# A change to a kernel

A Trainium2 kernel in Tile for eight cores. Each change is traced through the code before it is run; then its result is given, and at the end why.

## The kernel

This version passes the check below. Lines that stand in the diff are not repeated here, as marked.

~~~python
# ... lines 1 to 3 stand in the diff
import concourse.tile as tile
BF = mybir.dt.bfloat16
F32 = mybir.dt.float32
ACTF = mybir.ActivationFunctionType
ALU = mybir.AluOpType
AX = mybir.AxisListType
ENG = mybir.EngineType
NST = 16
def input_shard_spec():
    return {"x": (("core_a", "core_b", "hbm"), None, None, None)}
def host_tables():
    ident = np.eye(128, dtype=np.float32)
    permf = np.zeros((128, 128), np.float32)
    for c in range(8):
        for gg in range(2):
            for pr in range(8):
                permf[pr * 16 + (2 * c + gg + 1) % 16, c * 16 + gg * 8 + pr] = 1
    permb = np.zeros((128, 128), np.float32)
    for w in range(2):
        for s in range(4):
            for gg in range(2):
                for pr in range(8):
                    permb[w * 64 + s * 16 + gg * 8 + pr, s * 32 + pr * 4 + 2 * w + gg] = 1
    p = np.arange(128)
    lo_r = ((p & 7) < 4).astype(np.float32)
    lo_c = (((p >> 3) & 1) == 0).astype(np.float32)
    w1 = (p >= 64)
    msk = np.stack([lo_r, 1 - lo_r, np.where(w1, lo_c, 1), np.where(w1, 1 - lo_c, 1)], 1).astype(np.float32)
    permr = np.zeros((128, 128), np.float32)
    for w in range(2):
        for s in range(4):
# ... lines 35 to 41 stand in the diff
    out = outs[0][:, :, :, :]
    g1, b1 = ins["L0_conv_g1"], ins["L0_conv_b1"]
    w_qkv, b_qkv = ins["L0_conv_w_qkv"], ins["L0_conv_b_qkv"]
    rel_pos = ins["L0_conv_rel_pos"]
    w_proj, b_proj = ins["L0_conv_w_proj"], ins["L0_conv_b_proj"]
# ... lines 47 to 343 stand in the diff
~~~

## The check

Each version is built for the chip and then run in the instruction-level simulator with its race detector on. The run must end, and the outputs must be finite and agree with the reference within bounds. A version can fail by a data race, a semaphore race, a deadlock, NaN or inf, wrong values, a read of memory that it has not written, or a refusal by the build. The simulator fills memory that was never written with NaN and refuses most reads of bytes that still belong to an earlier tile. Tile gives a tile its slot at its first write; tiles of one tag take their slots in the order in which the code first writes them, while other ready work may be reordered; a deadlock over slots is found when the kernel is built.

## Change 1, to the kernel above

~~~diff
--- before.py
+++ after.py
@@ -1,3 +1,5 @@
+from contextlib import ExitStack
+import ml_dtypes
 import numpy as np
 from concourse import mybir, bass
 from concourse.libnrt import PhysicalAddress, get_dma_mask_from_physical, logical_to_physical_core_id
@@ -35,7 +37,7 @@
             for gg in range(2):
                 for pr in range(8):
                     permr[(7 - 4 * gg - s) * 8 + 7 - pr, w * 64 + s * 16 + gg * 8 + pr] = 1
-    return np.concatenate([ident, permf, permb, permr, msk], 1)
+    return np.concatenate([ident, permf, permb, permr], 1).astype(ml_dtypes.bfloat16), msk
 def kernel(tc, ins, outs):
     nc = tc.nc
     x = ins["x"][:, :, :, :]
@@ -47,297 +49,351 @@
     g2, b2 = ins["L0_conv_g2"], ins["L0_conv_b2"]
     w_m1, b_m1 = ins["L0_conv_w_mlp1"], ins["L0_conv_b_mlp1"]
     w_m2, b_m2 = ins["L0_conv_w_mlp2"], ins["L0_conv_b_mlp2"]
-    from contextlib import ExitStack
     with ExitStack() as es:
         es.enter_context(nc.allow_non_contiguous_dma(reason="small parameter vectors"))
         es.enter_context(nc.allow_low_precision("bf16 activations"))
+        es.enter_context(tc.manual_schedule())
         pers = es.enter_context(tc.tile_pool(name="pers", bufs=1))
         dpool = es.enter_context(tc.tile_pool(name="dram", bufs=1, space=bass.MemoryType.DRAM))
+        wk = es.enter_context(tc.tile_pool(name="wk", bufs=2))
         land = [dpool.tile([7, 128, 768], BF, name=f"land{i}") for i in range(NST)]
-        xt = []
+        xt = [pers.tile([128, 768], BF, name=f"x{i}") for i in range(NST)]
         def rows(i):
             b, r = divmod(i, 8)
             if r < 7:
                 return [(0, 128, b, 8 * r + 4, 8)]
             return [(0, 64, b, 60, 4), (64, 64, b, 0, 4)]
         def load(i):
-            t = pers.tile([128, 768], BF, name=f"x{i}")
             for p0, n, b, r0, nr in rows(i):
-                nc.sync.dma_start(out=t[p0:p0 + n, :], in_=x[b, r0:r0 + nr, :, :].rearrange("r (g s) c -> (r g) (s c)", s=4))
-            xt.append(t)
+                nc.sync.dma_start(out=xt[i][p0:p0 + n, :], in_=x[b, r0:r0 + nr, :, :].rearrange("r (g s) c -> (r g) (s c)", s=4))
+        perm_h, msk_h = host_tables()
+        perm_d = nc.inline_tensor(perm_h, name="host_tables_0")
+        msk_d = nc.inline_tensor(msk_h, name="host_tables_1")
+        one_d = nc.inline_tensor(np.ones((1, NST * 1024), ml_dtypes.bfloat16), name="host_tables_2")
+        perms = pers.tile([128, 512], BF, name="perms")
+        wq = pers.tile([96, 2, 576], BF, name="wq")
+        vecs = pers.tile([96, 4, 2], BF, name="vecs")
+        bq = pers.tile([96, 6], BF, name="bq")
+        wp = pers.tile([97, 2, 192], BF, name="wp")
+        bpr = pers.tile([1, 192], BF, name="bpr")
+        msk = pers.tile([128, 4], F32, name="msk")
+        relr = pers.tile([64, 6, 120], BF, name="relr")
+        w1 = pers.tile([96, 2, 768], BF, name="w1")
+        bm1 = pers.tile([128, 6], BF, name="bm1")
+        w2 = pers.tile([128, 6, 192], BF, name="w2")
+        b2bc = pers.tile([128, 192], BF, name="b2bc")
+        aTa = pers.tile([97, NST, 2, 512], BF, name="aTa")
+        aT = [aTa[:, i] for i in range(NST)]
+        def half(v):
+            return v[:].rearrange("(a p) -> p a", p=96)
         load(0)
-        tab_d = nc.inline_tensor(host_tables(), name="host_tables_0")
-        tab = pers.tile([128, 516], F32, name="tab")
-        nc.scalar.dma_start(out=tab[:], in_=tab_d[:, :])
-        wq = pers.tile([96, 2, 576], BF, name="wq")
         nc.scalar.dma_start(out=wq[:], in_=w_qkv[:, :].rearrange("(a p) n -> p a n", p=96))
-        vecs = pers.tile([96, 4, 2], BF, name="vecs")
-        for k, v in enumerate((g1, b1, g2, b2)):
-            nc.scalar.dma_start(out=vecs[:, k, :], in_=v[:].rearrange("(a p) -> p a", p=96))
-        bq = pers.tile([96, 6], BF, name="bq")
-        nc.scalar.dma_start(out=bq[:], in_=b_qkv[:].rearrange("(a p) -> p a", p=96))
-        wp = pers.tile([97, 2, 192], BF, name="wp")
-        nc.scalar.dma_start(out=wp[0:96, :, :], in_=w_proj[:, :].rearrange("(a p) n -> p a n", p=96))
-        bpr = pers.tile([1, 192], BF, name="bpr")
-        nc.scalar.dma_start(out=bpr[:], in_=b_proj[:].unsqueeze(0))
+        nc.scalar.dma_start(out=vecs[:, 0, :], in_=half(g1))
+        nc.scalar.dma_start(out=vecs[:, 1, :], in_=half(b1))
+        nc.scalar.dma_start(out=bq[:], in_=half(b_qkv))
+        nc.sync.dma_start(out=perms[:], in_=perm_d[:, :])
         load(1)
-        relr = pers.tile([64, 6, 120], BF, name="relr")
         rp = rel_pos[:, :, :]
         for cj in range(8):
             src = bass.AP(rp.tensor, rp.offset + cj, [[15, 8], [225, 6], [1, 113]])
-            nc.gpsimd.dma_start(out=relr[8 * cj:8 * cj + 8, :, 0:113], in_=src)
+            nc.sync.dma_start(out=relr[8 * cj:8 * cj + 8, :, 0:113], in_=src)
         load(2)
+        nc.sync.dma_start(out=msk[:], in_=msk_d[:, :])
         load(3)
-        w1 = pers.tile([96, 2, 768], BF, name="w1")
-        nc.sync.dma_start(out=w1[:], in_=w_m1[:, :].rearrange("(a p) n -> p a n", p=96))
-        bm1 = pers.tile([128, 6], BF, name="bm1")
-        nc.sync.dma_start(out=bm1[:], in_=b_m1[:].rearrange("(a p) -> p a", p=128))
-        w2 = pers.tile([128, 6, 192], BF, name="w2")
-        nc.sync.dma_start(out=w2[:], in_=w_m2[:, :].rearrange("(a p) n -> p a n", p=128))
-        b2bc = pers.tile([128, 192], BF, name="b2bc")
-        nc.sync.dma_start(out=b2bc[:], in_=b_m2[:].partition_broadcast(128))
+        nc.sync.dma_start(out=wp[0:96, :, :], in_=w_proj[:, :].rearrange("(a p) n -> p a n", p=96))
+        nc.sync.dma_start(out=bpr[:], in_=b_proj[:].unsqueeze(0))
+        nc.sync.dma_start(out=aTa[96:97, :, :, :], in_=one_d[:, :].rearrange("p (i a n) -> p i a n", i=NST, a=2))
         for i in range(4, NST):
             load(i)
-        perms = pers.tile([128, 512], BF, name="perms")
-        nc.vector.tensor_copy(perms[:], tab[:, 0:512])
+        nc.sync.dma_start(out=vecs[:, 2, :], in_=half(g2))
+        nc.sync.dma_start(out=vecs[:, 3, :], in_=half(b2))
+        nc.sync.dma_start(out=w1[:], in_=w_m1[:, :].rearrange("(a p) n -> p a n", p=96))
+        nc.sync.dma_start(out=bm1[:], in_=b_m1[:].rearrange("(a p) -> p a", p=128))
+        nc.sync.dma_start(out=w2[:], in_=w_m2[:, :].rearrange("(a p) n -> p a n", p=128))
+        nc.sync.dma_start(out=b2bc[:], in_=b_m2[:].partition_broadcast(128))
         ident, permf, permb, permr = (perms[:, 128 * k:128 * k + 128] for k in range(4))
         vecf = pers.tile([96, 4, 2], F32, name="vecf")
-        nc.vector.tensor_copy(vecf[:], vecs[:])
         wqs = pers.tile([96, 2, 576], BF, name="wqs")
         w1s = pers.tile([96, 2, 768], BF, name="w1s")
-        for a in range(2):
-            nc.vector.tensor_scalar(wqs[:, a, :], wq[:, a, :], vecf[:, 0, a:a + 1], None, ALU.mult)
         qkb = pers.tile([96, 6], F32, name="qkb")
         bm1f = pers.tile([128, 6], F32, name="bm1f")
         bvb = pers.tile([96, 2], BF, name="bvb")
-        with tc.tile_pool(name="ps0", bufs=1, space=bass.MemoryType.PSUM) as ps0:
-            pq = ps0.tile([96, 6], F32, name="pq")
+        mhalf = pers.tile([128, 4], F32, name="mhalf")
+        nc.gpsimd.memset(mhalf[:], -0.5)
+        EB = [pers.tile([128, 3, 4, 2, 64], BF, name=f"eb{k}") for k in range(2)]
+        NV = 3
+        V = [pers.tile([128, 4, 6, 33], BF, name=f"v{i}") for i in range(NV)]
+        for v in V:
+            nc.gpsimd.memset(v[:, :, :, 32:33], 1.0)
+        zr = pers.tile([128, NST, 24], F32, name="zr")
+        ot = [pers.tile([128, 768], BF, name=f"o{i}") for i in range(NST)]
+        S = {}
+        def setup_qkv(ps):
+            nc.vector.tensor_copy(vecf[:, 0:2, :], vecs[:, 0:2, :])
+            for a in range(2):
+                nc.vector.tensor_scalar(wqs[:, a, :], wq[:, a, :], vecf[:, 0, a:a + 1], None, ALU.mult)
+            pq = ps.tile([96, 6], F32, name="pq", tag="mm", bufs=3)
             for m in range(6):
                 for a in range(2):
                     nc.tensor.matmul(pq[:, m:m + 1], wq[:, a, 96 * m:96 * m + 96], vecs[:, 1, a:a + 1], start=(a == 0), stop=(a == 1))
             nc.vector.tensor_tensor(qkb[:], pq[:], bq[:], ALU.add)
-            nc.vector.tensor_copy(bvb[:], qkb[:, 4:6])
-            pb = ps0.tile([1, 192], F32, name="pb")
-            for a in range(2):
-                nc.tensor.matmul(pb[:], bvb[:, a:a + 1], wp[0:96, a, :], start=(a == 0), stop=(a == 1))
-            bo = pers.tile([1, 192], F32, name="bo")
-            nc.vector.tensor_tensor(bo[:], pb[:], bpr[:], ALU.add)
-            boh = pers.tile([1, 2, 192], BF, name="boh")
-            nc.vector.tensor_copy(boh[:, 0, :], bo[:])
-            nc.vector.tensor_tensor(boh[:, 1, :], bo[:], boh[:, 0, :], ALU.subtract)
-            nc.vector.tensor_copy(wp[96:97, :, :], boh[:])
-            for a in range(2):
-                nc.vector.tensor_scalar(w1s[:, a, :], w1[:, a, :], vecf[:, 2, a:a + 1], None, ALU.mult)
-            pm = ps0.tile([128, 6], F32, name="pm")
-            for m in range(6):
-                for a in range(2):
-                    nc.tensor.matmul(pm[:, m:m + 1], w1[:, a, 128 * m:128 * m + 128], vecs[:, 3, a:a + 1], start=(a == 0), stop=(a == 1))
-            nc.vector.tensor_tensor(bm1f[:], pm[:], bm1[:], ALU.add)
-        EB = [pers.tile([128, 3, 4, 2, 64], BF, name=f"eb{k}") for k in range(2)]
-        e0 = pers.tile([128, 6, 64], BF, name="e0")
-        e1 = pers.tile([128, 6, 64], BF, name="e1")
-        f0 = pers.tile([128, 6, 64], BF, name="f0")
-        f1 = pers.tile([128, 6, 64], BF, name="f1")
-        with tc.tile_pool(name="psr", bufs=1, space=bass.MemoryType.PSUM) as psr:
-            relj = psr.tile([128, 6, 128], F32, name="relj")
+        def setup_bias(ps):
+            relj = ps.tile([128, 6, 128], F32, name="relj", tag="sc", bufs=1)
             for k in range(3):
                 nc.tensor.matmul(relj[:, 2 * k:2 * k + 2, 0:113], permr[0:64, :], relr[:, 2 * k:2 * k + 2, 0:113], start=True, stop=True)
+            e0, e1, f0, f1 = (wk.tile([128, 6, 64], BF, name=f"e{k}", tag=f"e{k}", bufs=1) for k in range(4))
             for h in range(6):
                 for s in range(4):
                     nc.scalar.activation(e0[:, h, s * 16:s * 16 + 16].rearrange("p (g r) -> p g r", g=2),
                                          relj[:, h, 0:120].rearrange("p (r k) -> p r k", k=15)[:, :, s:8:4].rearrange("p r g -> p g r"), ACTF.Exp)
-        def mask_cols(dst, src):
-            d = dst[:].rearrange("p h (s a r) -> p (h s) a r", a=2, r=8)
-            s_ = src[:].rearrange("p h (s a r) -> p (h s) a r", a=2, r=8)
-            for v in range(2):
-                nc.vector.tensor_scalar(d[:, :, v, :], s_[:, :, v, :], tab[:, 514 + v:515 + v], None, ALU.mult)
-        def mask_rows(dst, src):
-            d = dst[:].rearrange("p h (q a r) -> p (h q) a r", a=2, r=4)
-            s_ = src[:].rearrange("p h (q a r) -> p (h q) a r", a=2, r=4)
-            for v in range(2):
-                nc.vector.tensor_scalar(d[:, :, v, :], s_[:, :, v, :], tab[:, 512 + v:513 + v], None, ALU.mult)
-        mask_cols(e1, e0)
-        mask_rows(f0, e0)
-        mask_rows(f1, e1)
-        for k, (lo, hi) in enumerate(((e0, e1), (f0, f1))):
-            for t in range(4):
-                srcT = hi if t == 3 else lo
-                nc.vector.tensor_copy(EB[k][:, :, t, :, :], srcT[:].rearrange("p (b a) i -> p a b i", b=2))
-        NV = 3
-        V = [pers.tile([128, 4, 6, 33], BF, name=f"v{i}") for i in range(NV)]
-        for v in V:
-            nc.vector.memset(v[:, :, :, 32:33], 1.0)
-        aT = [pers.tile([97, 2, 512], BF, name=f"at{i}") for i in range(NST)]
-        for a in aT:
-            nc.vector.memset(a[96:97, :, :], 1.0)
-        zr = pers.tile([128, NST, 24], F32, name="zr")
-        ot = [pers.tile([128, 768], BF, name=f"o{i}") for i in range(NST)]
-        wk = es.enter_context(tc.tile_pool(name="wk", bufs=2))
-        ps = es.enter_context(tc.tile_pool(name="ps", bufs=1, space=bass.MemoryType.PSUM))
-        def layernorm(src, name):
-            st = wk.tile([128, 4, 6], F32, name=f"st_{name}", tag="st", bufs=3)
-            mv = wk.tile([128, 4, 2], F32, name=f"mv_{name}", tag="mv", bufs=3)
-            rs = wk.tile([128, 4], F32, name=f"rs_{name}", tag="rs", bufs=3)
-            xn = wk.tile([128, 4, 192], BF, name=f"xn_{name}", tag="xn", bufs=3)
+            cols = "p h (s a r) -> p (h s) a r"
+            rws = "p h (s a r) -> p (h s) a r"
+            for dst, src, r, col in ((e1, e0, 8, 2), (f0, e0, 4, 0), (f1, e1, 4, 0)):
+                d = dst[:].rearrange("p h (q a r) -> p (h q) a r", a=2, r=r)
+                s_ = src[:].rearrange("p h (q a r) -> p (h q) a r", a=2, r=r)
+                for v in range(2):
+                    nc.gpsimd.tensor_scalar(d[:, :, v, :], s_[:, :, v, :], msk[:, col + v:col + v + 1], None, ALU.mult)
+            for k, (lo, hi) in enumerate(((e0, e1), (f0, f1))):
+                for t in range(4):
+                    srcT = hi if t == 3 else lo
+                    nc.gpsimd.tensor_copy(EB[k][:, :, t, :, :], srcT[:].rearrange("p (b a) i -> p a b i", b=2))
+        def setup_proj(ps):
+            nc.vector.tensor_copy(bvb[:], qkb[:, 4:6])
+            pb = ps.tile([1, 192], F32, name="pb", tag="mm", bufs=3)
+            for a in range(2):
+                nc.tensor.matmul(pb[:], bvb[:, a:a + 1], wp[0:96, a, :], start=(a == 0), stop=(a == 1))
+            bo = wk.tile([1, 192], F32, name="bo", tag="bo", bufs=1)
+            nc.vector.tensor_tensor(bo[:], pb[:], bpr[:], ALU.add)
+            boh = wk.tile([1, 2, 192], BF, name="boh", tag="boh", bufs=1)
+            nc.vector.tensor_copy(boh[:, 0, :], bo[:])
+            nc.vector.tensor_tensor(boh[:, 1, :], bo[:], boh[:, 0, :], ALU.subtract)
+            nc.vector.tensor_copy(wp[96:97, :, :], boh[:])
+        def setup_mlp(ps):
+            nc.vector.tensor_copy(vecf[:, 2:4, :], vecs[:, 2:4, :])
+            for a in range(2):
+                nc.gpsimd.tensor_scalar(w1s[:, a, :], w1[:, a, :], vecf[:, 2, a:a + 1], None, ALU.mult)
+            pm = ps.tile([128, 6], F32, name="pm", tag="mm", bufs=3)
+            for m in range(6):
+                for a in range(2):
+                    nc.tensor.matmul(pm[:, m:m + 1], w1[:, a, 128 * m:128 * m + 128], vecs[:, 3, a:a + 1], start=(a == 0), stop=(a == 1))
+            nc.vector.tensor_tensor(bm1f[:], pm[:], bm1[:], ALU.add)
+        def ln_stats(key, src):
+            st = wk.tile([128, 4, 6], F32, name="st", tag="st")
+            mv = wk.tile([128, 4, 2], F32, name="mv", tag="mv")
+            ve = wk.tile([128, 4], F32, name="ve", tag="ve")
+            rs = wk.tile([128, 4], F32, name="rs", tag="rs")
+            nm = wk.tile([128, 4], F32, name="nm", tag="nm")
+            nb = wk.tile([128, 4], F32, name="nb", tag="nb")
             for s in range(4):
                 nc.vector.bn_stats(st[:, s, :], src[:, s, :])
             for s in range(4):
                 nc.vector.bn_aggr(mv[:, s, :], st[:, s, :])
-            ve = wk.tile([128, 4], F32, name=f"ve_{name}", tag="ve", bufs=3)
             nc.gpsimd.tensor_scalar(ve[:], mv[:, :, 1], 1e-5, None, ALU.add)
             nc.gpsimd.tensor_tensor(rs[:], ve[:], mhalf[:], ALU.pow)
+            nc.gpsimd.tensor_scalar(nm[:], mv[:, :, 0], -1.0, None, ALU.mult)
+            nc.gpsimd.tensor_tensor(nb[:], nm[:], rs[:], ALU.mult)
+            S[key] = (src, mv, rs, nb)
+        def ln_apply(key, on_act):
+            src, mv, rs, nb = S.pop(key)
+            xn = wk.tile([128, 4, 192], BF, name="xn", tag="xn")
             for s in range(4):
-                nc.vector.tensor_scalar(xn[:, s, :], src[:, s, :], mv[:, s, 0:1], rs[:, s:s + 1], ALU.subtract, ALU.mult)
-            return xn
-        mhalf = pers.tile([128, 4], F32, name="mhalf")
-        nc.gpsimd.memset(mhalf[:], -0.5)
-        st_ = {}
-        def stage_a(i):
-            xs = xt[i][:].rearrange("p (s c) -> p s c", s=4)
-            xn = layernorm(xs, "a")
-            pt = ps.tile([96, 2, 512], BF, name="pt", tag="pt", bufs=1)
-            for a in range(2):
-                pv = pt[:, a, :].rearrange("p (c s q) -> p c s q", c=8, s=4)
-                for s in range(4):
-                    nc.tensor.transpose(pv[:, :, s, :], xn[:, s, 96 * a:96 * a + 96], permf)
-            hT = wk.tile([96, 2, 512], BF, name="hT", tag="hT")
-            nc.vector.tensor_copy(hT[:], pt[:])
-            qk = wk.tile([96, 4, 512], BF, name="qk", tag="qk")
-            for m in range(4):
-                pm_ = ps.tile([96, 512], F32, name="pqk", tag="mm", bufs=4)
-                for a in range(2):
-                    nc.tensor.matmul(pm_[:], wqs[:, a, 96 * m:96 * m + 96], hT[:, a, :], start=(a == 0), stop=(a == 1))
-                if m % 2 == 0:
-                    nc.scalar.activation(qk[:, m, :], pm_[:], ACTF.Identity, bias=qkb[:, m:m + 1])
+                if s >= 4 - on_act:
+                    nc.scalar.activation(xn[:, s, :], src[:, s, :], ACTF.Identity, bias=nb[:, s:s + 1], scale=rs[:, s:s + 1])
                 else:
-                    nc.vector.tensor_scalar(qk[:, m, :], pm_[:], qkb[:, m:m + 1], None, ALU.add)
-            v = V[i % NV]
-            for th in range(2):
-                pv_ = ps.tile([128, 2, 192], F32, name="pv", tag="mm", bufs=4)
-                for tt in range(2):
-                    t = 2 * th + tt
+                    nc.vector.tensor_scalar(xn[:, s, :], src[:, s, :], mv[:, s, 0:1], rs[:, s:s + 1], ALU.subtract, ALU.mult)
+            S[key] = xn
+        def xs_of(i):
+            return xt[i][:].rearrange("p (s c) -> p s c", s=4)
+        with tc.tile_pool(name="psa", bufs=1, space=bass.MemoryType.PSUM) as ps:
+            def a_fwd(i):
+                xn = S.pop(("a", i))
+                pt = ps.tile([96, 2, 512], BF, name="pt", tag="pt", bufs=2)
+                for a in range(2):
+                    pv = pt[:, a, :].rearrange("p (c s q) -> p c s q", c=8, s=4)
+                    for s in range(4):
+                        nc.tensor.transpose(pv[:, :, s, :], xn[:, s, 96 * a:96 * a + 96], permf)
+                hT = wk.tile([96, 2, 512], BF, name="hT", tag="hT")
+                nc.vector.tensor_copy(hT[:], pt[:])
+                S["h", i] = hT
+            def a_qkv(i):
+                hT = S.pop(("h", i))
+                qk = wk.tile([96, 4, 512], BF, name="qk", tag="qk")
+                for m in (0, 2, 1, 3):
+                    pm_ = ps.tile([96, 512], F32, name="pqk", tag="mm", bufs=3)
                     for a in range(2):
-                        nc.tensor.matmul(pv_[:, tt, :], hT[:, a, 128 * t:128 * t + 128], wqs[:, a, 384:576], start=(a == 0), stop=(a == 1))
-                dst = v[:, 2 * th:2 * th + 2, :, 0:32]
-                src = pv_[:].rearrange("p t (h d) -> p t h d", h=6)
-                nc.scalar.activation(dst, src, ACTF.Copy)
-            st_[i] = (qk, v)
-        def stage_b(i):
-            qk, v = st_[i]
-            sc = ps.tile([128, 3, 4, 2, 64], F32, name="sc", tag="sc", bufs=1)
-            for t in range(4):
-                for hb in range(2):
-                    for hh in range(3):
-                        for w in range(2):
-                            c0 = (2 * t + w) * 64
-                            nc.tensor.matmul(sc[64 * w:64 * w + 64, hh, t, hb, :],
-                                             qk[32 * hh:32 * hh + 32, 2 + hb, c0:c0 + 64],
-                                             qk[32 * hh:32 * hh + 32, hb, c0:c0 + 64], start=True, stop=True,
-                                             tile_position=(32 * hh, 64 * w))
-            pe = wk.tile([128, 3, 4, 2, 64], BF, name="pe", tag="pe")
-            nc.scalar.activation(pe[:], sc[:], ACTF.Exp, scale=float(32 ** -0.5))
-            pp = wk.tile([128, 3, 4, 2, 64], BF, name="pp", tag="pp")
-            nc.vector.tensor_tensor(pp[:], pe[:], EB[1 if i % 8 == 7 else 0][:], ALU.mult)
-            st_[i] = (v, pp)
-        def stage_c(i):
-            v, pp = st_.pop(i)
-            po = [ps.tile([128, 2, 6, 33], F32, name=f"po{k}", tag="mm", bufs=4) for k in range(2)]
-            for ph in range(2):
-                for tt in range(2):
-                    for h in range(6):
-                        hb, hh = divmod(h, 3)
-                        for w in range(2):
-                            k = w ^ ph
-                            t = 2 * k + tt
-                            nc.tensor.matmul(po[k][64 * w:64 * w + 64, tt, h, :],
-                                             pp[64 * w:64 * w + 64, hh, t, hb, :],
-                                             v[64 * w:64 * w + 64, t, h, :], start=True, stop=True,
-                                             tile_position=(64 * w, 64 * w))
-            at = wk.tile([128, 4, 192], BF, name="atk", tag="atk")
-            for k in range(2):
-                z = zr[:, i, 12 * k:12 * k + 12]
-                nc.vector.reciprocal(z, po[k][:, :, :, 32])
-                zz = z.rearrange("p (t h) -> p t h", t=2)
-                nc.vector.tensor_tensor(at[:, 2 * k:2 * k + 2, :].rearrange("p t (h d) -> p t h d", h=6),
-                                        po[k][:, :, :, 0:32], zz.unsqueeze(3).to_broadcast([128, 2, 6, 32]), ALU.mult)
-            pt = ps.tile([96, 2, 512], BF, name="pt", tag="pt", bufs=1)
-            for a in range(2):
-                pv = pt[:, a, :].rearrange("p (q g) -> p q g", g=16)
+                        nc.tensor.matmul(pm_[:], wqs[:, a, 96 * m:96 * m + 96], hT[:, a, :], start=(a == 0), stop=(a == 1))
+                    if m != 2:
+                        nc.scalar.activation(qk[:, m, :], pm_[:], ACTF.Identity, bias=qkb[:, m:m + 1])
+                    else:
+                        nc.vector.tensor_scalar(qk[:, m, :], pm_[:], qkb[:, m:m + 1], None, ALU.add)
+                v = V[i % NV]
+                for th in range(2):
+                    pv_ = ps.tile([128, 2, 192], F32, name="pv", tag="mm", bufs=3)
+                    for tt in range(2):
+                        t = 2 * th + tt
+                        for a in range(2):
+                            nc.tensor.matmul(pv_[:, tt, :], hT[:, a, 128 * t:128 * t + 128], wqs[:, a, 384:576], start=(a == 0), stop=(a == 1))
+                    nc.scalar.activation(v[:, 2 * th:2 * th + 2, :, 0:32], pv_[:].rearrange("p t (h d) -> p t h d", h=6), ACTF.Copy)
+                S["q", i] = (qk, v)
+            def a_scores(i):
+                qk, v = S.pop(("q", i))
+                sc = ps.tile([128, 3, 4, 2, 64], F32, name="sc", tag="sc", bufs=1)
                 for t in range(4):
-                    nc.tensor.transpose(pv[:, :, 4 * t:4 * t + 4], at[:, t, 96 * a:96 * a + 96], permb)
-            d = aT[i][0:96, :, :].rearrange("p a (q g) -> p (a q) g", g=16)
-            s_ = pt[:].rearrange("p a (q g) -> p (a q) g", g=16)
-            nc.scalar.activation(d[:, :, 1:16], s_[:, :, 0:15], ACTF.Copy)
-            nc.scalar.activation(d[:, :, 0:1], s_[:, :, 15:16], ACTF.Copy)
-        for step in range(NST + 2):
-            if step >= 2:
-                stage_c(step - 2)
-            if 1 <= step <= NST:
-                stage_b(step - 1)
-            if step < NST:
-                stage_a(step)
-        def stage_d(i):
-            xs = xt[i][:].rearrange("p (s c) -> p s c", s=4)
-            xm = wk.tile([128, 4, 192], BF, name="xm", tag="xm", bufs=3)
-            for th in range(2):
-                pp_ = ps.tile([128, 2, 192], F32, name="ppr", tag="mm", bufs=4)
-                for tt in range(2):
-                    s = 2 * th + tt
+                    for hb in range(2):
+                        for hh in range(3):
+                            for w in range(2):
+                                c0 = (2 * t + w) * 64
+                                nc.tensor.matmul(sc[64 * w:64 * w + 64, hh, t, hb, :],
+                                                 qk[32 * hh:32 * hh + 32, 2 + hb, c0:c0 + 64],
+                                                 qk[32 * hh:32 * hh + 32, hb, c0:c0 + 64], start=True, stop=True,
+                                                 tile_position=(32 * hh, 64 * w))
+                pe = wk.tile([128, 3, 4, 2, 64], BF, name="pe", tag="pe")
+                nc.scalar.activation(pe[:], sc[:], ACTF.Exp, scale=float(32 ** -0.5))
+                S["s", i] = (v, pe)
+            def a_table(i):
+                v, pe = S.pop(("s", i))
+                pp = wk.tile([128, 3, 4, 2, 64], BF, name="pp", tag="pp")
+                nc.vector.tensor_tensor(pp[:], pe[:], EB[1 if i % 8 == 7 else 0][:], ALU.mult)
+                S["t", i] = (v, pp)
+            def a_pv(i):
+                v, pp = S.pop(("t", i))
+                po = [ps.tile([128, 2, 6, 33], F32, name=f"po{k}", tag="mm", bufs=3) for k in range(2)]
+                for ph in range(2):
+                    for tt in range(2):
+                        for h in range(6):
+                            hb, hh = divmod(h, 3)
+                            for w in range(2):
+                                k = w ^ ph
+                                t = 2 * k + tt
+                                nc.tensor.matmul(po[k][64 * w:64 * w + 64, tt, h, :],
+                                                 pp[64 * w:64 * w + 64, hh, t, hb, :],
+                                                 v[64 * w:64 * w + 64, t, h, :], start=True, stop=True,
+                                                 tile_position=(64 * w, 64 * w))
+                at = wk.tile([128, 4, 192], BF, name="atk", tag="atk")
+                for k in range(2):
+                    z = zr[:, i, 12 * k:12 * k + 12]
+                    nc.vector.reciprocal(z, po[k][:, :, :, 32])
+                    zz = z.rearrange("p (t h) -> p t h", t=2)
+                    nc.vector.tensor_tensor(at[:, 2 * k:2 * k + 2, :].rearrange("p t (h d) -> p t h d", h=6),
+                                            po[k][:, :, :, 0:32], zz.unsqueeze(3).to_broadcast([128, 2, 6, 32]), ALU.mult)
+                S["p", i] = at
+            def a_back(i):
+                at = S.pop(("p", i))
+                pt = ps.tile([96, 2, 512], BF, name="pt", tag="pt", bufs=2)
+                for a in range(2):
+                    pv = pt[:, a, :].rearrange("p (q g) -> p q g", g=16)
+                    for t in range(4):
+                        nc.tensor.transpose(pv[:, :, 4 * t:4 * t + 4], at[:, t, 96 * a:96 * a + 96], permb)
+                d = aT[i][0:96, :, :].rearrange("p a (q g) -> p (a q) g", g=16)
+                s_ = pt[:].rearrange("p a (q g) -> p (a q) g", g=16)
+                nc.scalar.activation(d[:, :, 1:16], s_[:, :, 0:15], ACTF.Copy)
+                nc.scalar.activation(d[:, :, 0:1], s_[:, :, 15:16], ACTF.Copy)
+            ok = lambda i: 0 <= i < NST
+            ln_stats(("a", 0), xs_of(0))
+            setup_qkv(ps)
+            for k in range(1, NST + 5):
+                if ok(k - 1):
+                    ln_apply(("a", k - 1), 2)
+                if k == 1:
+                    setup_bias(ps)
+                if ok(k - 2):
+                    a_fwd(k - 2)
+                if ok(k - 3):
+                    a_scores(k - 3)
+                if ok(k):
+                    ln_stats(("a", k), xs_of(k))
+                if ok(k - 4):
+                    a_pv(k - 4)
+                if ok(k - 5):
+                    a_back(k - 5)
+                if ok(k - 3):
+                    a_table(k - 3)
+                if ok(k - 2):
+                    a_qkv(k - 2)
+                if k == 3:
+                    setup_proj(ps)
+                if k == 5:
+                    setup_mlp(ps)
+        with tc.tile_pool(name="psb", bufs=1, space=bass.MemoryType.PSUM) as ps:
+            def b_proj(i):
+                xs = xs_of(i)
+                xm = wk.tile([128, 4, 192], BF, name="xm", tag="xm")
+                for th in range(2):
+                    pp_ = ps.tile([128, 2, 192], F32, name="ppr", tag="mm", bufs=3)
+                    for tt in range(2):
+                        s = 2 * th + tt
+                        for a in range(2):
+                            nc.tensor.matmul(pp_[:, tt, :], aT[i][:, a, 128 * s:128 * s + 128], wp[:, a, :], start=(a == 0), stop=(a == 1))
+                    nc.vector.tensor_tensor(xm[:, 2 * th:2 * th + 2, :], pp_[:], xs[:, 2 * th:2 * th + 2, :], ALU.add)
+                ln_stats(("b", i), xm)
+                xb = wk.tile([128, 4, 192], BF, name="xb", tag="xb", bufs=4)
+                nc.gpsimd.tensor_tensor(xb[:], xm[:], b2bc[:].unsqueeze(1).to_broadcast([128, 4, 192]), ALU.add)
+                S["x", i] = xb
+            def b_fwd(i):
+                xn = S.pop(("b", i))
+                pt = ps.tile([96, 2, 512], BF, name="pt", tag="pt", bufs=1)
+                for a in range(2):
+                    for s in range(4):
+                        nc.tensor.transpose(pt[:, a, 128 * s:128 * s + 128], xn[:, s, 96 * a:96 * a + 96], ident)
+                hT = wk.tile([96, 2, 512], BF, name="hT2", tag="hT")
+                nc.vector.tensor_copy(hT[:], pt[:])
+                S["h", i] = hT
+            def b_up(i):
+                hT = S.pop(("h", i))
+                gl = wk.tile([128, 6, 512], BF, name="gl", tag="gl")
+                for m in range(6):
+                    pg = ps.tile([128, 512], F32, name="pg", tag="pg", bufs=4)
                     for a in range(2):
-                        nc.tensor.matmul(pp_[:, tt, :], aT[i][:, a, 128 * s:128 * s + 128], wp[:, a, :], start=(a == 0), stop=(a == 1))
-                nc.vector.tensor_tensor(xm[:, 2 * th:2 * th + 2, :], pp_[:], xs[:, 2 * th:2 * th + 2, :], ALU.add)
-            xn = layernorm(xm, "d")
-            xb = wk.tile([128, 4, 192], BF, name="xb", tag="xb", bufs=3)
-            nc.gpsimd.tensor_tensor(xb[:], xm[:], b2bc[:].unsqueeze(1).to_broadcast([128, 4, 192]), ALU.add)
-            pt = ps.tile([96, 2, 512], BF, name="pt", tag="pt", bufs=1)
-            for a in range(2):
-                for s in range(4):
-                    nc.tensor.transpose(pt[:, a, 128 * s:128 * s + 128], xn[:, s, 96 * a:96 * a + 96], ident)
-            hT = wk.tile([96, 2, 512], BF, name="hT2", tag="hT")
-            nc.vector.tensor_copy(hT[:], pt[:])
-            st_[i] = (hT, xb)
-        def stage_e(i):
-            hT, xb = st_.pop(i)
-            gl = wk.tile([128, 6, 512], BF, name="gl", tag="gl")
-            for m in range(6):
-                pg = ps.tile([128, 512], F32, name="pg", tag="mm", bufs=4)
-                for a in range(2):
-                    nc.tensor.matmul(pg[:], w1s[:, a, 128 * m:128 * m + 128], hT[:, a, :], start=(a == 0), stop=(a == 1))
-                nc.scalar.activation(gl[:, m, :], pg[:], ACTF.Gelu, bias=bm1f[:, m:m + 1])
-            o = ot[i][:].rearrange("p (s c) -> p s c", s=4)
-            for th in range(2):
-                p2 = ps.tile([128, 2, 192], F32, name="p2", tag="mm", bufs=4)
-                for tt in range(2):
-                    s = 2 * th + tt
-                    for m in range(6):
-                        nc.tensor.matmul(p2[:, tt, :], gl[:, m, 128 * s:128 * s + 128], w2[:, m, :], start=(m == 0), stop=(m == 5))
-                nc.vector.tensor_tensor(o[:, 2 * th:2 * th + 2, :], p2[:], xb[:, 2 * th:2 * th + 2, :], ALU.add)
-        for step in range(NST + 1):
-            if step >= 1:
-                stage_e(step - 1)
-            if step < NST:
-                stage_d(step)
-        with tc.collective(replica_groups=[list(range(8))], shared_outs=[l[:] for l in land], sems=NST) as cc:
-            for arm in tc.SwitchCoreId([ENG.Pool, ENG.SP], n=256):
-                rank = arm.logical % 8
-                base = arm.logical - rank
-                ph0 = logical_to_physical_core_id(base, arm.node_id_4)
-                if rank == 0:
-                    tot = 0
-                    for r in range(1, 8):
-                        phr = logical_to_physical_core_id(base + r, arm.node_id_4)
-                        tot += get_dma_mask_from_physical(phr, ph0).bit_count()
-                    cc.wait_entry_barrier(synchronizes=[land[0][:]])
-                else:
-                    pa = PhysicalAddress.from_phys(ph0, node_id=arm.node_id_4)
-                    mask = get_dma_mask_from_physical(arm.pa.phys, ph0)
-                for i in range(NST):
-                    if rank:
-                        cc.remote_dma(land[i][rank - 1], ot[i][:], remote_sem=cc.sems[i],
-                                      pid=pa.pnc, routing_id=pa.rid, dma_engine_mask=mask)
-                    else:
-                        cc.wait_inc(cc.sems[i], tot, acquire=[land[i][:]])
-                        for p0, n, b, r0, nr in rows(i):
-                            nc.sync.dma_start(out=out[b, r0:r0 + nr, :, :].rearrange("r (g s) c -> (r g) (s c)", s=4), in_=ot[i][p0:p0 + n, :])
-                            dst = out[2:16, r0:r0 + nr, :, :].rearrange("(k b) r (g s) c -> k b (r g) (s c)", b=2, s=4)[:, b]
-                            nc.sync.dma_start(out=dst, in_=land[i][:, p0:p0 + n, :])
+                        nc.tensor.matmul(pg[:], w1s[:, a, 128 * m:128 * m + 128], hT[:, a, :], start=(a == 0), stop=(a == 1))
+                    nc.scalar.activation(gl[:, m, :], pg[:], ACTF.Gelu, bias=bm1f[:, m:m + 1])
+                S["g", i] = gl
+            def b_down(i):
+                gl, xb = S.pop(("g", i)), S.pop(("x", i))
+                o = ot[i][:].rearrange("p (s c) -> p s c", s=4)
+                for th in range(2):
+                    p2 = ps.tile([128, 2, 192], F32, name="p2", tag="mm", bufs=3)
+                    for tt in range(2):
+                        s = 2 * th + tt
+                        for m in range(6):
+                            nc.tensor.matmul(p2[:, tt, :], gl[:, m, 128 * s:128 * s + 128], w2[:, m, :], start=(m == 0), stop=(m == 5))
+                    nc.vector.tensor_tensor(o[:, 2 * th:2 * th + 2, :], p2[:], xb[:, 2 * th:2 * th + 2, :], ALU.add)
+            with tc.collective(replica_groups=[list(range(8))], shared_outs=[l[:] for l in land], sems=NST) as cc:
+                state = {"open": False}
+                def gather(send, store):
+                    for arm in tc.SwitchCoreId([ENG.Pool, ENG.SP], n=256):
+                        rank = arm.logical % 8
+                        base = arm.logical - rank
+                        ph0 = logical_to_physical_core_id(base, arm.node_id_4)
+                        if rank == 0:
+                            if not ok(store):
+                                continue
+                            i = store
+                            tot = 0
+                            for r in range(1, 8):
+                                phr = logical_to_physical_core_id(base + r, arm.node_id_4)
+                                tot += get_dma_mask_from_physical(phr, ph0).bit_count()
+                            if i == 0:
+                                cc.wait_entry_barrier(synchronizes=[land[0][:]])
+                            cc.wait_inc(cc.sems[i], tot, acquire=[land[i][:]])
+                            for p0, n, b, r0, nr in rows(i):
+                                nc.sync.dma_start(out=out[b, r0:r0 + nr, :, :].rearrange("r (g s) c -> (r g) (s c)", s=4), in_=ot[i][p0:p0 + n, :])
+                                dst = out[2:16, r0:r0 + nr, :, :].rearrange("(k b) r (g s) c -> k b (r g) (s c)", b=2, s=4)[:, b]
+                                nc.sync.dma_start(out=dst, in_=land[i][:, p0:p0 + n, :])
+                        elif ok(send):
+                            pa = PhysicalAddress.from_phys(ph0, node_id=arm.node_id_4)
+                            cc.remote_dma(land[send][rank - 1], ot[send][:], remote_sem=cc.sems[send],
+                                          pid=pa.pnc, routing_id=pa.rid,
+                                          dma_engine_mask=get_dma_mask_from_physical(arm.pa.phys, ph0))
+                for k in range(NST + 5):
+                    if ok(k - 2):
+                        b_fwd(k - 2)
+                    if ok(k - 1):
+                        ln_apply(("b", k - 1), 0)
+                    if ok(k):
+                        b_proj(k)
+                    if ok(k - 2):
+                        b_up(k - 2)
+                    if ok(k - 3):
+                        b_down(k - 3)
+                    if k >= 4:
+                        gather(k - 4, k - 5)
~~~

### Trace

1. The hunks in order.
 - Imports: `ExitStack` moves to the top and `ml_dtypes` is added.
 - `host_tables` returns bf16 permutations [128,512] and an F32 `msk` [128,4].
 - Setup: `tc.manual_schedule()` is added, `wk` opens early, loads are reordered, and `rel_pos` moves from the gpsimd queue to sync. `aTa` [97,16,2,512] replaces sixteen `at{i}`, and its ones row arrives by DMA.
 - Setup arithmetic becomes `setup_qkv`, `setup_bias`, `setup_proj` and `setup_mlp`, inside PSUM pool `psa`, tags `mm` and `sc`.
 - Layernorm splits into `ln_stats` and `ln_apply`, with new tiles `nm` and `nb`; two of four slices run on ScalarE in phase A.
 - The attention stages become seven functions driven by `k`.
 - Phase B moves to pool `psb`, with a `pg` tag.
 - The gather becomes 17 small `SwitchCoreId` blocks inside the collective.

2. Tables. The old masks were `tab[:, 512 + v]` for rows and `tab[:, 514 + v]` for columns. The new tuples give column 2 with r=8 and column 0 with r=4, reading `msk[:, col + v:col + v + 1]`. These are the same columns. A permutation of zeros and ones is exact in bf16. `perms` and `msk` are each filled by one DMA with matching dtype. Names `cols` and `rws` are unused. Closed.

3. Moved loads. HWDGE cannot cast, so does `relr` (BF) get a bf16 source? The dtype of `rel_pos` is not printed. The other inputs landed in BF tiles through sync or scalar in the passing code, which is consistent with bf16 inputs throughout, but it does not prove it for this tensor. A residual risk stays. The source's largest offset is 7 + 7·15 + 5·225 + 112 = 1349, the last element of 6·225 = 1350.

4. `relr` is written in columns 0:113, and the matmuls read 0:113. `setup_bias` reads `relj[:, h, 0:120]` as r×15, then `s:8:4`: the largest index is 7·15 + 7 = 112. No unwritten column is read. Each `relj` matmul writes two 512-byte blocks, so the k=0, 1 and 2 outputs lie at bytes 0, 1024 and 2048, none across a 2 KiB bank.

5. Row 96 of `aTa`. One DMA writes `aTa[96:97, :, :, :]` with 16·2·512 = 16384 ones, exactly the width of `one_d`. `a_back` writes `aT[i][0:96, :, :]`, and 16 column groups (1:16 and 0:1) cover everything. `b_proj` reads all 97 rows after both. In the view, a steps 512 and q steps 16 over 32, so `(a q)` merges. `wp[96:97]` is written by `setup_proj` at k=3, before `psb` opens.

6. Setup operands. `vecs` columns 0 and 1 arrive before `vecf[:, 0:2, :]` is copied; columns 2 and 3 are loaded later and copied in `setup_mlp`. `pq` reads `vecs[:, 1]`, and `pm` reads `vecs[:, 3]`. `mhalf` is set before the first `ln_stats`. GpSimd now multiplies `e*`, fills `EB` and makes `w1s`; all are SBUF. The Trainium skill's page on the GPSIMD engine bars PSUM there, and none of its new operands is in PSUM: `relj` is read by ScalarE, `pm` by VectorE. Its cores own fixed partitions and these operations stay in their own partitions.

7. PSUM totals. `psa`: `pt` [96,2,512] BF is 2048 bytes, two slots, 2 banks; `mm` is one bank, three slots, 3; `sc` is 1536 fp32 = 6144 bytes, 3. That is 8. `psb`: `mm` 3, `pt` 1, `pg` 4, again 8. The Trainium skill's page on PSUM gives eight banks, so each pool fills it exactly. `psa` closes before `psb` opens.

8. Row tiles in one bank? In `sc`, each hh spans 4·2·64 = 512 fp32, one bank, so the three row tiles use three banks. In `a_pv`, `k = w ^ ph` keeps the two row tiles in different `po` tiles within a phase, and the two phases write different quadrants of each tile. Each of these matmuls starts and stops its own group; the two-matmul groups elsewhere finish before the next group starts in their bank.

9. Phase A slots, with program order now fixed. Could a first write precede the reads that free its slot? At k=1, `ln_apply(0)` writes xn(0) and `ln_stats(1)` takes the second statistics slot. At k=2, xn(1) takes the second xn slot, `a_fwd(0)` reads xn(0), stats(2) reuses slot 0, which apply(0) read at k=1, then `a_qkv(0)` runs. At k=3, xn(2) reuses xn(0)'s slot, already read; `a_scores(0)` reads qk(0); `a_table(0)` writes pp(0). At k=10: xn(9) over xn(7), read at k=9; pe(7); po and at(6); `a_back(5)` reads at(5) while at(6) holds the other slot. at(6)'s slot came from at(4), read at k=9. pp(7) reuses pp(5), read by `a_pv(5)` at k=9. At k=20, only `a_back(15)` is left. Nothing waits on a later instruction.

10. `V[i % 3]`: `a_qkv(i)` writes at step i+2, `a_pv(i)` reads at i+4, and `a_qkv(i+3)` overwrites at i+5. Column 32 is set once by memset, and only 0:32 is rewritten. `EB` is produced at k=1 and first read at k=3. In `a_pv`, two of three `mm` slots are held, consumed by VectorE before the next `mm` user in the text; the two `pt` slots are likewise emptied within each call.

11. Layernorm on ScalarE: `scale=rs`, `bias=nb`, with nb = (−mean)·rs, gives (x − mean)·rs, the same formula. Both are written by GpSimd first. In phase B `on_act` is 0, so nb is written and not read; this leaves no missing reader to hold the slot.

12. Phase B slots. At k=0, `b_proj(0)`. At k=3: `b_fwd(1)` reads xn(1), apply(2) writes xn(2), `b_proj(3)` takes xb slot 3, `b_up(1)` writes gl(1), `b_down(0)` reads gl(0) and xb(0). At k=4, xb(4) reuses xb(0), read at k=3. So are four `xb` buffers enough? Live at the peak are k, k−1, k−2 and k−3, exactly four. xm(k) reuses xm(k−2), last read by apply at k−1. gl(k−2) reuses gl(k−4), read at k−1. It closes with no spare slot.

13. Gather. k runs 4 to 20: send is 0..16 and store −1..15, `ok` rejecting −1 and 16. ot(send) is finished by `b_down` at step send+3, one step earlier. Rank 0 reads ot(store) at store+5. Each core's own order is as before: rank 0 meets the entry barrier, then waits on sems[0..15]; others send 0..15. Each `cc.sems[i]` has one wait at `tot`, the sum of the seven mask counts; senders use the same masks.

14. Can rank 0's wait stall the ring? Its blocked Pool and SP hold up its own later layernorms, but the other seven ranks take no wait on rank 0's stores in the printed lines, so their sends complete and the wait is met. Whether the builder accepts 17 switches, some arms empty, inside a collective is not shown.

15. SBUF: persistent tiles come to about 112 KiB (x and o 24 KiB each, `aTa` 32 KiB), `wk` to about 56 KiB. This is well below the roughly 208 KiB usable.

16. Weighing. No printed line gives a fault. The tightest new access is `xb` with four slots, closed by `b_down(k - 3)` reading the slot one step before `b_proj` takes it again. What remains are builder questions: repeated core switches inside the collective, `manual_schedule`, and the dtype of `rel_pos`. The forecast is a pass.

Verdict before the run: it passes the check (chance of passing: 72 in 100).

### Result

The version passed the check.

## Why change 1 passed

A near version deadlocked:

~~~text
concourse.bass_interp.DeadlockException: Deadlock detected!
 Core 0 deadlocked waiting for Sem96 (barrier_Pool_Activation_PE_DVE_SP_gather), sem=3 is_ge 4 in instruction I-39361
 Core 0 deadlocked waiting for Sem97 (barrier_Pool_Activation_PE_DVE_SP_release), sem=0 is_ge 1 in instruction I-39353
~~~

From that version to this one:

~~~diff
--- before.py
+++ after.py
@@ -385,5 +385,5 @@
                                           pid=pa.pnc, routing_id=pa.rid,
                                           dma_engine_mask=get_dma_mask_from_physical(arm.pa.phys, ph0))
-                for k in range(NST + 6):
+                for k in range(NST + 5):
                     if ok(k - 2):
                         b_fwd(k - 2)
@@ -398,3 +398,2 @@
                     if k >= 4:
                         gather(k - 4, k - 5)
-                gather(NST, NST - 1)
~~~

The place most easily broken is the number of times rank 0 stores each slot. `for k in range(NST + 5)` with `if k >= 4: gather(k - 4, k - 5)` makes 17 calls: send 0 to 16, store −1 to 15. `ok` drops send 16 and store −1, so each `cc.sems[i]` meets one remote send from each of seven ranks and one `cc.wait_inc(cc.sems[i], tot, ...)`.

The near version ran `range(NST + 6)`. Its k=20 call already stored slot 15, and its k=21 call, `gather(17, 16)`, left both arms empty. The extra `gather(NST, NST - 1)` then took rank 0's arm with store 15 again, while `ok(16)` stopped every sender. Rank 0 thus announced a second `tot` on `cc.sems[15]` that nobody would send.

A settled rule decides it: a `wait_inc` as written here holds no engine, but later accesses to the acquired buffer, here the second reads of `land[15]`, wait for the count, and every count announced in this way is awaited at the kernel's end.

The message fits: only core 0 is named, and its engine barrier has sem=3 where 4 is needed. The missing engine is likely SP, which issues the `land[i]` stores; the message does not name it.

On a chip. No chip run of this version is shown, and a pass in the simulator leaves that open.

The trace in hindsight. Step 13 decided it: it counted sends and stores and found one wait per semaphore. Two steps hold false words. Step 1: "seven functions" for attention; there are six: `a_fwd`, `a_qkv`, `a_scores`, `a_table`, `a_pv`, `a_back`. Step 14: "Its blocked Pool and SP hold up its own later layernorms"; `wait_inc` here blocks no engine; it holds later accesses to `land[i]`, which the sync queue reads and no layernorm does.

Step 16 ranked `xb` as the tightest access rather than the gather's bounds. The pass settles in the simulator the doubts of steps 3, 14 and 16: the dtype of `rel_pos`, the 17 switches with empty arms, and `manual_schedule`. Those rested on unprinted facts.

To carry over. When a gather moves into a software-pipelined loop, list the send and store index of every call, the tail included, and check that each store's announced count is matched by one set of sends.
